# Second folding stage on GpSimd for the FFN layer norm's sum of squares, with the Vector engine's measure step rearranged around it

A Trainium2 kernel in raw Bass, reviewed for correctness before it was run.

## The reference

~~~python
import numpy as np
import jax
import jax.numpy as jnp
def _softmax(x, axis=-1):
    return jax.nn.softmax(x, axis=axis)
def _gelu(x):
    return jax.nn.gelu(x, approximate=True)
def _silu(x):
    return jax.nn.silu(x)
def _sigmoid(x):
    return jax.nn.sigmoid(x)
def _layernorm(x, axis=-1, eps=1e-05):
    m = jnp.mean(x, axis=axis, keepdims=True)
    v = jnp.var(x, axis=axis, keepdims=True)
    return (x - m) / jnp.sqrt(v + eps)
def _scatter_add(tgt, idx, src, axis=0):
    return tgt.at[idx].add(src)
def _segment_sum(src, seg, n):
    return jax.ops.segment_sum(src, seg, n)
kernel_name = 'mk_metaformer_d1_conv_nchw128_r2_545e35'
def setup_inputs(seed: int=0):
    np.random.seed(seed)
    _w = jnp.asarray
    def _rec_inputs():
        import jax
        import jax.numpy as jnp
        _gk = jax.random.key(seed)
        x = -0.000125 + 0.9999 * jax.random.normal(jax.random.fold_in(_gk, 1), (4, 64, 128, 128), jnp.float32)
        return x
    x = _rec_inputs()
    def _L0_conv_setup():
        import jax, jax.numpy as jnp
        import numpy as np
        def _conv1x1(x, W, b):
            return jnp.einsum('oc,bchw->bohw', W, x) + b[None, :, None, None]
        key = jax.random.key(seed)
        ks = jax.random.split(key, 9)
        B, Cin, H, W = (4, 64, 128, 128)
        Ck, Cv = (64, 64)
        s = 0.02
        return {'x': jax.random.normal(ks[0], (B, Cin, H, W), dtype=jnp.float32), 'Wk': jax.random.normal(ks[1], (Ck, Cin), dtype=jnp.float32) * s, 'bk': jax.random.normal(ks[2], (Ck,), dtype=jnp.float32) * s, 'Wq': jax.random.normal(ks[3], (Ck, Cin), dtype=jnp.float32) * s, 'bq': jax.random.normal(ks[4], (Ck,), dtype=jnp.float32) * s, 'Wv': jax.random.normal(ks[5], (Cv, Cin), dtype=jnp.float32) * s, 'bv': jax.random.normal(ks[6], (Cv,), dtype=jnp.float32) * s, 'Wr': jax.random.normal(ks[7], (Cin, Cv), dtype=jnp.float32) * s, 'br': jax.random.normal(ks[8], (Cin,), dtype=jnp.float32) * s, 'head_count': 8}
    _L0_conv_all = _L0_conv_setup()
    _L0_conv_in = {k: v for k, v in _L0_conv_all.items() if k in ('Wk', 'bk', 'Wq', 'bq', 'Wv', 'bv', 'Wr', 'br')}
    del _L0_conv_all
    def _L0_ffn_setup():
        import jax, jax.numpy as jnp
        import numpy as np
        B, N, D, C, E, K = (8, 4096, 64, 64, 8, 2)
        key = jax.random.key(seed)
        k0, k1, k2 = jax.random.split(key, 3)
        x = jax.random.normal(k0, (B, N, D), dtype=jnp.float32)
        router_w = jax.random.normal(k1, (D, E), dtype=jnp.float32) * 0.05
        router_b = jnp.zeros((E,), dtype=jnp.float32)
        expert_w = jax.random.normal(k2, (E, D, C), dtype=jnp.float32) * (1.0 / np.sqrt(D))
        expert_b = jnp.zeros((E, C), dtype=jnp.float32)
        return {'x': x, 'router_w': router_w, 'router_b': router_b, 'expert_w': expert_w, 'expert_b': expert_b}
    _L0_ffn_all = _L0_ffn_setup()
    _L0_ffn_in = {k: v for k, v in _L0_ffn_all.items() if k in ('router_w', 'router_b', 'expert_w', 'expert_b')}
    del _L0_ffn_all
    return {'x': x, 'L0_conv_Wk': _L0_conv_in['Wk'], 'L0_conv_bk': _L0_conv_in['bk'], 'L0_conv_Wq': _L0_conv_in['Wq'], 'L0_conv_bq': _L0_conv_in['bq'], 'L0_conv_Wv': _L0_conv_in['Wv'], 'L0_conv_bv': _L0_conv_in['bv'], 'L0_conv_Wr': _L0_conv_in['Wr'], 'L0_conv_br': _L0_conv_in['br'], 'L0_ffn_router_w': _L0_ffn_in['router_w'], 'L0_ffn_router_b': _L0_ffn_in['router_b'], 'L0_ffn_expert_w': _L0_ffn_in['expert_w'], 'L0_ffn_expert_b': _L0_ffn_in['expert_b']}
def reference(x, L0_conv_Wk, L0_conv_bk, L0_conv_Wq, L0_conv_bq, L0_conv_Wv, L0_conv_bv, L0_conv_Wr, L0_conv_br, L0_ffn_router_w, L0_ffn_router_b, L0_ffn_expert_w, L0_ffn_expert_b):
    import jax
    import jax.numpy as jnp
    def _L0_conv_ref(x, Wk, bk, Wq, bq, Wv, bv, Wr, br, head_count):
        import jax, jax.numpy as jnp
        import numpy as np
        def _conv1x1(x, W, b):
            return jnp.einsum('oc,bchw->bohw', W, x) + b[None, :, None, None]
        B, Cin, H, W = x.shape
        N = H * W
        Ck = Wk.shape[0]
        Cv = Wv.shape[0]
        hk = Ck // head_count
        hv = Cv // head_count
        k = jax.nn.relu(_conv1x1(x, Wk, bk).reshape(B, head_count, hk, N))
        q = jax.nn.relu(_conv1x1(x, Wq, bq).reshape(B, head_count, hk, N))
        v = _conv1x1(x, Wv, bv).reshape(B, head_count, hv, N)
        context = jnp.einsum('bhkn,bhvn->bhkv', k, v)
        attended = jnp.einsum('bhkv,bhkn->bhvn', context, q)
        agg = attended.reshape(B, Cv, H, W)
        return _conv1x1(agg, Wr, br)
    def _L0_ffn_ref(x, router_w, router_b, expert_w, expert_b):
        import jax, jax.numpy as jnp
        import numpy as np
        B, N, D, C, E, K = (8, 4096, 64, 64, 8, 2)
        router_probs = jax.nn.softmax(x @ router_w + router_b, axis=-1)
        top_p, top_i = jax.lax.top_k(router_probs, K)
        top_p = top_p / jnp.sum(top_p, axis=-1, keepdims=True)
        expert_out = jnp.einsum('bnd,edc->bnec', x, expert_w) + expert_b
        gathered = jnp.take_along_axis(expert_out, top_i[..., None], axis=2)
        return jnp.einsum('bnk,bnkc->bnc', top_p, gathered)
    def _gn(v, G=32, eps=1e-05):
        B_, C_, H_, W_ = v.shape
        g = v.reshape(B_, G, C_ // G, H_, W_)
        m = jnp.mean(g, axis=(2, 3, 4), keepdims=True)
        s = jnp.var(g, axis=(2, 3, 4), keepdims=True)
        return ((g - m) / jnp.sqrt(s + eps)).reshape(v.shape)
    def _ln_c(v, eps=1e-06):
        m = jnp.mean(v, axis=1, keepdims=True)
        s = jnp.var(v, axis=1, keepdims=True)
        return (v - m) / jnp.sqrt(s + eps)
    def _ln_t(v, eps=1e-05):
        m = jnp.mean(v, axis=-1, keepdims=True)
        s = jnp.var(v, axis=-1, keepdims=True)
        return (v - m) / jnp.sqrt(s + eps)
    def _to_tokens(v):
        B_, C_, H_, W_ = v.shape
        return v.reshape(B_, C_, H_ * W_).transpose(0, 2, 1)
    def _from_tokens(t, like):
        B_, C_, H_, W_ = like.shape
        return t.transpose(0, 2, 1).reshape(B_, C_, H_, W_)
    x = x + _L0_conv_ref(_ln_c(x), L0_conv_Wk, L0_conv_bk, L0_conv_Wq, L0_conv_bq, L0_conv_Wv, L0_conv_bv, L0_conv_Wr, L0_conv_br, 8)
    t = _to_tokens(x)
    t = t + _L0_ffn_ref(_ln_t(t), L0_ffn_router_w, L0_ffn_router_b, L0_ffn_expert_w, L0_ffn_expert_b)
    x = _from_tokens(t, x)
    return x
_drawn_inputs = setup_inputs
def setup_inputs(seed=0):
    import zlib
    import numpy as np
    out = dict(_drawn_inputs(seed))
    spreads = {'L0_ffn_router_b': (0.0, 0.1), 'L0_ffn_expert_b': (0.0, 0.295)}
    factors = {'L0_conv_br': 3.255}
    for name, (base, spread) in spreads.items():
        noise = np.random.default_rng([zlib.crc32(name.encode()), seed]).standard_normal(out[name].shape)
        drawn = base * np.exp(spread * noise) if base else spread * noise
        out[name] = jnp.asarray(drawn.astype(out[name].dtype))
    for name, factor in factors.items():
        out[name] = (out[name] * factor).astype(out[name].dtype)
    return out
~~~

## The kernel before

This version passed the check below.

Parts that the change does not touch are left out, as marked.

~~~python
from contextlib import ExitStack
import numpy as np
import concourse.bass as bass
from concourse import mybir
ALU = mybir.AluOpType
ACT = mybir.ActivationFunctionType
AX_X = mybir.AxisListType.X
F32 = mybir.dt.float32
F16 = mybir.dt.float16
BF16 = mybir.dt.bfloat16
P = 128
BATCH, C, HW = 4, 64, 128 * 128
HEADS = 8
E = 8
S = 2
NT = 512
NJ = NT // P
TPB = HW // (S * NT)
TILES = BATCH * TPB
GR = NJ * S
SE = S * E
CHUNKS = E // 2 * S
KIND = 8
LO = 2.0 ** -11
EPS_CONV, EPS_FFN = 1e-6, 1e-5
BIG = 1e30
QUAD = 4
QUADS = TPB // QUAD
QJ, QG = QUAD * NJ, QUAD * GR
PAIRS = E // 2
AHEAD_STEPS = 6
AHEAD = 2
NLG = SE + S
# ... lines 34 to 62 left out
def metaformer_block(nc, x, Wk, bk, Wq, bq, Wv, bv, Wr, br, router_w, router_b, expert_w, expert_b,
# ... lines 64 to 66 left out
    with ExitStack() as ctx:
        def sb(name, shape, dt=F32):
            return ctx.enter_context(nc.sbuf_tensor(name, shape, dt))
        def sem(name):
            return ctx.enter_context(nc.semaphore(name))
# ... lines 72 to 75 left out
        same_head, bias_rows = same_head[0:C, :], bias_rows[0:SE, :]
        sel = sb("sel", [P, CHUNKS, P], F16)
        eye16 = sb("eye16", [P, P], F16)
        w_nat = sb("w_nat", [P, 4, P])
        w_cen = sb("w_cen", [P, 3, P])
        w_mean = sb("w_mean", [P, 3])
        wk_bd = sb("wk_bd", [P, P])
        wq_bd = sb("wq_bd", [P, P])
        wvT = sb("wvT", [P, C])
        wrT = sb("wrT", [P, C])
        bk_row = sb("bk_row", [1, 4, C])
        bk_part = sb("bk_part", [1, 2, C], BF16)
        bk_rows = sb("bk_rows", [P, NT // C, C], BF16)
        ones16 = sb("ones16", [P, P], BF16)
        zeros16 = sb("zeros16", [P, P + 1], BF16)
        bq_col = sb("bq_col", [P, 1])
        br_col = sb("br_col", [P, 1])
        bv_row = sb("bv_row", [P, C])
        rb_row = sb("rb_row", [P, E])
        rw_nat = sb("rw_nat", [P, P])
        turn_route = sb("turn_route", [P, P + NLG])
        ew_nat = sb("ew_nat", [P, E // 2, C])
        ew = sb("ew", [P, E // 2, C])
        eb_in = sb("eb_in", [SE, P])
        eb_nat = sb("eb_nat", [P, P])
        eb_left = sb("eb_left", [P, 2, P])
        eb_part = sb("eb_part", [P, 3, P], BF16)
        eb_rows = sb("eb_rows", [P, P], BF16)
        xin = sb("xin", [P, 2, NT])
        xT = sb("xT", [P, 2, NT])
        sq = sb("sq", [P, 2, NT])
        stat = sb("stat", [P, 7, GR])
        xnT = sb("xnT", [P, 2, NJ, P + 1])
        xn = sb("xn", [P, 2, NT])
        keys = sb("keys", [P, 2, NT])
        kept = sb("kept", [P, TPB * NT])
        table_out = sb("table_out", [P, 2])
        s_sb = sb("s_sb", [P, P + 1])
        sT_sb = sb("sT_sb", [P, P])
        ctx_sb = sb("ctx_sb", [P, C])
        ctxT_sb = sb("ctxT_sb", [C, P])
        att = sb("att", [P, P])
        x1 = sb("x1", [P, 2, NT])
        sq_half = sb("sq_half", [P, 2, GR, C // 2])
        lg = sb("lg", [P, TPB * NJ, NLG])
        ssq = sb("ssq", [P, TPB, GR])
        bstat = sb("bstat", [P, 5, TPB * GR])
        gstat = sb("gstat", [P, 6, QG])
        gl = sb("gl", [P, QG, E])
        gd = sb("gd", [P, 2, QG, E])
        gex = sb("gex", [P, QG, E])
        gk = sb("gk", [P, 2, QG, E])
        g2 = sb("g2", [P, QJ, 2, SE])
        gT = sb("gT", [P, QJ, P], F16)
        x1d = sb("x1d", [P, 2, S, NT])
        grows = sb("grows", [P, 2, NT], F16)
        gbs = sb("gbs", [P, PAIRS, NT])
        z = sb("z", [P, CHUNKS, NT])
        osb = sb("osb", [P, 2, NT])
        bank = [ctx.enter_context(nc.psum_tensor(f"bank{i}", [P, NT], F32)) for i in range(8)]
        bA, bB, bC, bD, bE, bF, bG, bH = bank
        attn_bank = [bB, bD]
        gb_bank = [[bC, bE], [bF, bG]]
        out_bank = [bH, bA]
        identity_in = sem("identity_in")
        const_in = sem("const_in")
        cleared = sem("cleared")
        keys_in = sem("keys_in")
        weights_in = sem("weights_in")
        weights_by_pool = sem("weights_by_pool")
        set_dve = sem("set_dve")
        set_pe = sem("set_pe")
        x_in = [sem(f"x_in{i}") for i in range(2)]
        xT_ready = sem("xT_ready")
        xT_copied = sem("xT_copied")
        xT_squared = sem("xT_squared")
        stat_own = sem("stat_own")
        norm_own = sem("norm_own")
        dev_root = sem("dev_root")
        norm_done = sem("norm_done")
        xn_ready = sem("xn_ready")
        xn_copied = sem("xn_copied")
        k_ready = sem("k_ready")
        k_done = sem("k_done")
        q_ready = sem("q_ready")
        q_done = sem("q_done")
        sum_done = sem("sum_done")
        fin_pe = sem("fin_pe")
        fin_dve = sem("fin_dve")
        attn_ready = sem("attn_ready")
        x1_done = sem("x1_done")
        x1_kept = sem("x1_kept")
        routed = sem("routed")
        x1_squared = sem("x1_squared")
        lg_copied = sem("lg_copied")
        half_summed = sem("half_summed")
        ssq_done = sem("ssq_done")
        dev_done = sem("dev_done")
        gate_dve = sem("gate_dve")
        exp_done = sem("exp_done")
        high_done = sem("high_done")
        low_done = sem("low_done")
        x1d_in = [sem(f"x1d_in{i}") for i in range(2)]
        gT_ready = sem("gT_ready")
        grows_done = sem("grows_done")
        gb_ready = [sem(f"gb_ready{s}") for s in range(S)]
        gb_copied = sem("gb_copied")
        z_dve = sem("z_dve")
        z_pool = sem("z_pool")
        prod_done = sem("prod_done")
        out_done = sem("out_done")
        stored = [sem(f"stored{i}") for i in range(2)]
        credit = {norm_done: 2, sum_done: 2, q_ready: 2, routed: 4, x1_kept: 2, x1_done: 2, ssq_done: 2, half_summed: 2,
                  out_done: 2, grows_done: 2, xT_squared: 1, xn_copied: 1, k_done: 1, q_done: 1, x1_squared: 1,
                  lg_copied: 1, gT_ready: 1, stored[0]: 16, stored[1]: 16,
                  z_dve: PAIRS, gb_copied: PAIRS, z_pool: PAIRS, prod_done: CHUNKS, gb_ready[0]: 2 * PAIRS, low_done: 2}
        credit = {s.name: n for s, n in credit.items()}
        N_FIN_PE, N_FIN_DVE, N_STAT, N_DEV = 4, 6, 9, 7
        N_GATE = 20
        N_SET_KQ, N_SET_V, N_SET_KEYS, N_SET_DVE = 11, 14, 23, 38
        N_KEYS_IN, N_LOADS, N_POOL_LOADS = S * 2 + 1, S * 2 + 2, S * 4 + 1
        def done(eng, signal, n, more=0):
            eng.wait_ge(signal, n + (more + credit.get(signal.name, 0)))
        def give_credit(eng, *signals):
            for s in signals:
                eng.sem_inc(s, credit[s.name])
        z_done = [z_dve, z_pool]
        gates_read = [z_dve, gb_copied]
        block = ctx.enter_context(nc.Block())
        @block.sync
        def _(sp):
            def load_x(b, i, u):
                for s in range(S):
                    sp.dma_start(xin[C * s:C * s + C, u, :], x_t[b, s, :, i, :]).then_inc(x_in[u], 16)
            def spread(i, u):
                for s in range(S):
                    for d in range(2):
                        sp.dma_start(x1d[C * d:C * d + C, u, s, :],
                                     kept[C * s:C * s + C, bass.ds(i * NT, NT)]).then_inc(x1d_in[u], 16)
            def store(b, i, u):
                for s in range(S):
                    sp.dma_start(o_t[b, s, :, i, :], osb[C * s:C * s + C, u, :]).then_inc(stored[u], 16)
            give_credit(sp, *stored)
            sp.dma_start(k32[:, :], const32).then_inc(identity_in, 16)
            for u in range(2):
                load_x(0, u, u)
            sp.wait_ge(cleared, 1)
            for s in range(S):
                rows = slice(C * s, C * s + C)
                sp.dma_start(w_nat[rows, 0, rows], Wk).then_inc(keys_in, 16)
                sp.dma_start(w_nat[rows, 1, rows], Wq).then_inc(keys_in, 16)
            sp.dma_start(bk_row[0:1, 0, :], bk.rearrange("(a c) -> a c", a=1)).then_inc(keys_in, 16)
            for s in range(S):
                rows = slice(C * s, C * s + C)
                sp.dma_start(bq_col[rows, :], bq.rearrange("(c a) -> c a", a=1)).then_inc(weights_in, 16)
                sp.dma_start(br_col[rows, :], br.rearrange("(c a) -> c a", a=1)).then_inc(weights_in, 16)
# ... lines 232 to 236 left out
            def batch(b, has_next):
# ... lines 238 to 245 left out
                with sp.Fori(0, TPB // 2 - 1) as pair:
                    i = 2 * pair
                    for u in range(2):
                        done(sp, x1_done, b * TPB + i + u + 1)
                        load_x(b, i + u + 2, u)
                done(sp, x1_kept, b * TPB + 2)
                for u in range(2):
                    spread(u, u)
                done(sp, x1_kept, b * TPB + TPB)
                if has_next:
                    for u in range(2):
                        load_x(b + 1, u, u)
                with sp.Fori(0, TPB // 2 - 1) as pair:
                    i = 2 * pair
                    for u in range(2):
                        t = b * TPB + i + u
                        for s in range(S):
                            done(sp, z_done[s], t * PAIRS + PAIRS)
                        spread(i + u + 2, u)
                        done(sp, out_done, t + 1)
                        store(b, i + u, u)
                for u in range(2):
                    if has_next:
                        done(sp, xT_ready, b * TPB + TPB + u + 1)
                        load_x(b + 1, u + 2, u)
                    done(sp, out_done, b * TPB + TPB - 1 + u)
                    store(b, TPB - 2 + u, u)
            for u in range(2):
                done(sp, xT_ready, u + 1)
                load_x(0, u + 2, u)
            with sp.Fori(0, BATCH - 1) as b:
                batch(b, True)
            batch(BATCH - 1, False)
            for u in range(2):
                done(sp, stored[u], 16 * S * TILES // 2)
        def over_experts(a):
            return a.unsqueeze(2).to_broadcast([P, QG, E])
        def by_half(a):
            return a.rearrange("p (a s) e -> p a s e", s=S)
        def of_channels(a):
            return a.rearrange("p (g c) -> p g c", c=C)
        part_tiles = [slice(0, QUAD), slice(QUAD, 2 * QUAD), slice(2 * QUAD, TPB)]
        PARTS = len(part_tiles)
        def part_groups(part):
            return slice(part_tiles[part].start * GR, part_tiles[part].stop * GR)
        def gT_kinds(k0, copies):
            return gT[:, :, k0 * SE:(k0 + copies) * SE].rearrange("p a (k r) -> p a k r", k=copies)
        def gate_copies(kind, copies):
            return g2[:, :, kind, :].unsqueeze(2).to_broadcast([P, QJ, copies, SE])
        @block.gpsimd
        def _(pool):
            for tile in (w_nat, rw_nat, eb_in):
                pool.memset(tile[:], 0.0).then_inc(cleared, 1)
            give_credit(pool, z_pool, half_summed)
            pool.wait_ge(cleared, 3)
            for s in range(S):
                rows = slice(C * s, C * s + C)
                pool.dma_start(w_nat[0:C, 2, rows], Wv).then_inc(weights_by_pool, 16)
                pool.dma_start(rw_nat[rows, E * s:E * s + E], router_w).then_inc(weights_by_pool, 16)
                pool.dma_start(ew_nat[rows, :, :], expert_w.rearrange("(p a) d c -> a d p c", a=2)[s]
                               ).then_inc(weights_by_pool, 16)
                pool.dma_start(eb_in[E * s:E * s + E, rows], expert_b).then_inc(weights_by_pool, 16)
            pool.dma_start(w_nat[0:C, 3, 0:C], Wr).then_inc(weights_by_pool, 16)
            def products(b, i, u):
                t = b * TPB + i + u
                pool.wait_ge(x1d_in[u], b * (32 * TPB) + i * 32 + 64)
                for j in range(PAIRS):
                    c = j * S + 1
                    done(pool, gb_copied, t * PAIRS + j + 1)
                    done(pool, prod_done, t * CHUNKS, c + 1 - CHUNKS)
                    pool.tensor_tensor(z[:, c, :], gbs[:, j, :], x1d[:, u, 1, :], ALU.mult).then_inc(z_pool, 1)
            with pool.Fori(0, BATCH) as b:
                with pool.Fori(0, TPB // 2) as pair:
                    for u in range(2):
                        t = b * TPB + 2 * pair + u
                        done(pool, x1_squared, t + 1)
                        done(pool, ssq_done, t, -1)
                        pool.tensor_tensor(sq_half[:, u], of_channels(sq[:, u, :])[:, :, 0:C // 2],
                                           of_channels(sq[:, u, :])[:, :, C // 2:C], ALU.add).then_inc(half_summed, 1)
                with pool.Fori(0, TPB // 2) as pair:
                    for u in range(2):
                        products(b, 2 * pair, u)
        @block.scalar
        def _(act):
            give_credit(act, x1_kept, grows_done, gb_copied, xT_squared, xn_copied, k_done, q_done, x1_squared, low_done)
            def take_x(t, u):
                act.wait_ge(xT_ready, t + 1)
                done(act, norm_done, t, -1)
                nc.scalar.copy(xT[:, u, :], bD[:, :]).then_inc(xT_copied, 1)
                nc.scalar.activation(sq[:, u, :], bD[:, :], ACT.Square, scale=C ** -0.5).then_inc(xT_squared, 1)
            def root(t):
                act.wait_ge(stat_own, t * N_STAT + 6)
                nc.scalar.activation(stat[:, 6, :], stat[:, 3, :], ACT.Sqrt).then_inc(norm_own, 1)
            def take_xn(t, u):
                act.wait_ge(xn_ready, t + 1)
                done(act, q_ready, t, -1)
                nc.scalar.copy(xn[:, u, :], bB[:, :]).then_inc(xn_copied, 1)
            def batch(b, has_next):
                t0 = b * TPB
                def take_keys(t, u):
                    act.wait_ge(k_ready, t + 1)
                    done(act, sum_done, t, -1)
                    nc.scalar.activation(keys[:, u, :], bC[:, :], ACT.Relu).then_inc(k_done, 1)
                def take_queries(i, u):
                    done(act, q_ready, t0 + i + u + 1)
                    nc.scalar.activation(kept[:, bass.ds((i + u) * NT, NT)], bH[:, :], ACT.Relu,
                                         bias=bq_col[:, 0:1]).then_inc(q_done, 1)
                with act.Fori(0, TPB // 2 - 1) as pair:
                    i = 2 * pair
                    for u in range(2):
                        take_x(t0 + i + u + 2, u)
                        take_keys(t0 + i + u, u)
                        take_queries(i, u)
                        root(t0 + i + u + 2)
                        take_xn(t0 + i + u + 1, 1 - u)
                take_keys(t0 + TPB - 2, 0)
                take_xn(t0 + TPB - 1, 1)
                take_keys(t0 + TPB - 1, 1)
                take_queries(TPB - 2, 0)
                take_queries(TPB - 2, 1)
                def keep(i, u):
                    t = t0 + i + u
                    done(act, x1_done, t + 1)
                    done(act, attn_ready, t + 1)
                    nc.scalar.copy(kept[:, bass.ds((i + u) * NT, NT)], x1[:, u, :]).then_inc(x1_kept, 1)
                    done(act, half_summed, t, -1)
                    for k, half in enumerate((bA, bC)):
                        done(act, routed, 2 * t + k + 1)
                        both = half[:, 0:2 * (P + NLG)].rearrange("p (j n) -> p j n", j=2)
                        ins = nc.scalar.activation(sq[:, u, 2 * k * P:2 * (k + 1) * P].rearrange("p (j n) -> p j n", j=2),
                                                   both[:, :, 0:P], ACT.Square, scale=C ** -0.5)
                        if k == 1:
# ... lines 378 to 408 left out
                def copy_gates(t, *js):
                    for j in js:
                        act.wait_ge(gb_ready[1], t * PAIRS + j + 1)
                        done(act, z_pool, t * PAIRS, j + 1 - PAIRS)
                        nc.scalar.copy(gbs[:, j, :], gb_bank[1][j % 2][:, :]).then_inc(gb_copied, 1)
                with act.Fori(0, QUAD // 2) as pair:
# ... lines 415 to 469 left out
        def _(dve):
# ... lines 471 to 476 left out
            def newton(out, root, variance, work):
                return [lambda: dve.scalar_tensor_tensor(work[0], root, -0.5, root, ALU.mult, ALU.mult),
                        lambda: dve.tensor_tensor(work[1], work[0], variance, ALU.mult),
                        lambda: dve.scalar_tensor_tensor(out, work[1], 1.5, root, ALU.add, ALU.mult)]
            def sum_x(t, u):
                own = t * N_STAT
                dve.wait_ge(xT_copied, t + 1)
                dve.tensor_reduce(stat[:, 0, :], xT[:, u, :].rearrange("p (g c) -> p g c", c=C),
                                  AX_X, ALU.add).then_inc(stat_own, 1)
                dve.wait_ge(stat_own, own + 1)
                dve.scalar_tensor_tensor(stat[:, 1, :], stat[:, 0, :], 1.0 / C ** 2, stat[:, 0, :],
                                         ALU.mult, ALU.mult).then_inc(stat_own, 1)
            def vary_x(t, u):
                own = t * N_STAT
                done(dve, xT_squared, t + 1)
                dve.tensor_reduce(stat[:, 2, :], sq[:, u, :].rearrange("p (g c) -> p g c", c=C),
                                  AX_X, ALU.add).then_inc(stat_own, 1)
                dve.wait_ge(stat_own, own + 3)
                dve.tensor_tensor(stat[:, 3, :], stat[:, 2, :], stat[:, 1, :], ALU.subtract).then_inc(stat_own, 1)
                dve.wait_ge(stat_own, own + 4)
                dve.tensor_scalar(stat[:, 4, :], stat[:, 3, :], 0.0, EPS_CONV, ALU.max, ALU.add).then_inc(stat_own, 1)
                dve.wait_ge(stat_own, own + 5)
                dve.reciprocal(stat[:, 3, :], stat[:, 4, :]).then_inc(stat_own, 1)
# ... lines 500 to 502 left out
            def normalise(t, u):
                own = t * N_STAT
                dve.wait_ge(norm_own, t + 1)
                for k, step in enumerate(newton(stat[:, 5, :], stat[:, 6, :], stat[:, 4, :], (stat[:, 0, :], stat[:, 1, :]))):
                    if k:
                        dve.wait_ge(stat_own, own + 6 + k)
                    step().then_inc(stat_own, 1)
                dve.wait_ge(stat_own, own + N_STAT)
                done(dve, sum_done, t, -1)
                dve.tensor_tensor(xnT[:, u, :, 0:P].rearrange("p j (s c) -> p j s c", s=S),
                                  xT[:, u, :].rearrange("p (j s c) -> p j s c", j=NJ, s=S),
                                  stat[:, 5, :].rearrange("p (j s) -> p j s", s=S).unsqueeze(3)
                                  .to_broadcast([P, NJ, S, C]), ALU.mult).then_inc(norm_done, 1)
            give_credit(dve, norm_done, x1_done, ssq_done, out_done, z_dve, lg_copied)
            then(dve.memset(ones16[:, :], 1.0), False)
            then(dve.memset(zeros16[:, :], 0.0), False)
# ... lines 519 to 525 left out
            def less_mean(k, rows, width):
                then(dve.tensor_reduce(w_mean[0:rows, k:k + 1], w_nat[0:rows, k, 0:width], AX_X, ALU.add))
                then(dve.tensor_scalar(w_mean[0:rows, k:k + 1], w_mean[0:rows, k:k + 1], -1.0 / C, None, ALU.mult))
                if k < 2:
                    then(dve.scalar_tensor_tensor(w_cen[:, k, :], same_half, w_mean[:, k:k + 1], w_nat[:, k, :],
                                                  ALU.mult, ALU.add))
                else:
                    then(dve.tensor_scalar(w_cen[0:C, k, :], w_nat[0:C, k, :], w_mean[0:C, k:k + 1], None, ALU.add))
            dve.wait_ge(keys_in, 16 * N_KEYS_IN)
            less_mean(0, P, P)
# ... lines 536 to 557 left out
            then(dve.tensor_copy(turn_route[:, P:P + SE], bA[:, P:P + SE]), False)
            then(dve.tensor_copy(turn_route[:, P + SE:P + NLG], half_mean), False)
            then(dve.tensor_copy(eb_nat[:, :], bA[:, 0:P]))
            then(dve.tensor_copy(eb_part[:, 0, :], eb_nat[:, :]))
            then(dve.tensor_tensor(eb_left[:, 0, :], eb_nat[:, :], eb_part[:, 0, :], ALU.subtract))
            then(dve.tensor_copy(eb_part[:, 1, :], eb_left[:, 0, :]))
            then(dve.tensor_tensor(eb_left[:, 1, :], eb_left[:, 0, :], eb_part[:, 1, :], ALU.subtract))
            then(dve.tensor_copy(eb_part[:, 2, :], eb_left[:, 1, :]))
            then(dve.tensor_scalar(eb_left[:, 0, :], eb_part[:, 0, :], part_scale[:, 0:1], None, ALU.mult))
            then(dve.scalar_tensor_tensor(eb_left[:, 1, :], eb_part[:, 1, :], part_scale[:, 1:2],
                                          eb_left[:, 0, :], ALU.mult, ALU.add))
            then(dve.scalar_tensor_tensor(eb_rows[:, :], eb_part[:, 2, :], part_scale[:, 2:3],
                                          eb_left[:, 1, :], ALU.mult, ALU.add))
            assert n_set[0] == N_SET_DVE
            def batch(b, has_next):
                t0 = b * TPB
                with dve.Fori(0, TPB // 2 - 1) as pair:
                    for u in range(2):
                        t = t0 + 2 * pair + u + 2
                        measure_x(t, u)
                        normalise(t, u)
                dve_f, pe_f = b * N_FIN_DVE, b * N_FIN_PE
                done(dve, sum_done, t0 + TPB)
                dve.tensor_copy(s_sb[:, :], bE[:, 0:P + 1]).then_inc(fin_dve, 1)
                dve.wait_ge(fin_pe, pe_f + 1)
                dve.tensor_tensor(sT_sb[:, :], bF[:, 0:P], same_half, ALU.mult).then_inc(fin_dve, 1)
                dve.wait_ge(fin_pe, pe_f + 2)
                dve.scalar_tensor_tensor(ctx_sb[:, :], bv_row[:, :], s_sb[:, P:P + 1], bG[:, 0:C],
                                         ALU.mult, ALU.add).then_inc(fin_dve, 1)
                dve.wait_ge(fin_pe, pe_f + 3)
                dve.tensor_tensor(ctxT_sb[:, :], bF[0:C, 0:P], same_head, ALU.mult).then_inc(fin_dve, 1)
                dve.wait_ge(fin_pe, pe_f + 4)
                dve.tensor_copy(att[0:C, 0:C], bG[0:C, 0:C]).then_inc(fin_dve, 1)
                dve.tensor_copy(att[C:P, C:P], bG[C:P, 0:C]).then_inc(fin_dve, 1)
                def residual(h, u):
                    t = t0 + h * 2 + u
                    dve.wait_ge(attn_ready, t + 1)
                    dve.wait_ge(x_in[u], b * (32 * TPB) + h * 32 + (16 * TPB + 32))
                    done(dve, routed, 2 * t, -2)
                    done(dve, x1_kept, t, -1)
                    dve.scalar_tensor_tensor(x1[:, u, :], attn_bank[u][:, :], br_col[:, 0:1], xin[:, u, :],
                                             ALU.add, ALU.add).then_inc(x1_done, 1)
                def measure(t, i, u, *between):
                    for step in between:
                        step()
                    done(dve, half_summed, t + 1)
                    dve.tensor_reduce(ssq[:, i + u, :], sq_half[:, u], AX_X, ALU.add).then_inc(ssq_done, 1)
                def deviations(part):
                    g = part_groups(part)
                    tiles = part_tiles[part]
                    n = PARTS * b + part
                    mean = lg[:, tiles.start * NJ:tiles.stop * NJ, SE:NLG]
                    k = [0]
                    def step(fn):
                        def run():
                            if k[0] == 4:
                                dve.wait_ge(dev_root, n + 1)
                            elif k[0]:
                                dve.wait_ge(dev_done, n * N_DEV + k[0])
                            else:
                                done(dve, ssq_done, t0 + tiles.stop)
                                done(dve, lg_copied, t0 + tiles.stop)
                            k[0] += 1
                            fn().then_inc(dev_done, 1)
                        return run
                    steps = [
                        lambda: dve.tensor_tensor(bstat[:, 0, g].rearrange("p (a s) -> p a s", s=S), mean, mean,
                                                  ALU.mult),
                        lambda: dve.tensor_tensor(bstat[:, 1, g], ssq[:, tiles, :].rearrange("p t g -> p (t g)"),
                                                  bstat[:, 0, g], ALU.subtract),
                        lambda: dve.tensor_scalar(bstat[:, 2, g], bstat[:, 1, g], 0.0, EPS_FFN, ALU.max, ALU.add),
                        lambda: dve.reciprocal(bstat[:, 0, g], bstat[:, 2, g]),
                        *newton(bstat[:, 3, g], bstat[:, 4, g], bstat[:, 2, g], (bstat[:, 1, g], bstat[:, 0, g]))]
                    assert len(steps) == N_DEV
                    return [step(fn) for fn in steps]
                def gate_steps(q, part, issued=0):
                    n = b * QUADS + q
                    own = n * N_GATE
                    first = first_wins.unsqueeze(1).to_broadcast([P, QG, E])
                    kinds = g2[:, :, :, :].rearrange("p a k (s e) -> p a k s e", s=S)
                    over_dev = by_half(over_experts(bstat[:, 3, bass.ds(q * QG, QG)]))
                    k = [issued]
                    def step(fn):
                        def run():
                            if k[0]:
                                dve.wait_ge(gate_dve, own + k[0])
                            k[0] += 1
                            fn().then_inc(gate_dve, 1)
                        return run
                    def choose():
# ... lines 648 to 665 left out
                    def lowest(j):
                        return lambda: dve.tensor_reduce(gstat[:, 1, :], gk[:, j], AX_X, ALU.max)
                    def mask(j):
                        return lambda: dve.tensor_tensor(gk[:, j], gk[:, j], over_experts(gstat[:, 1, :]),
                                                         ALU.is_equal)
                    steps = [
                        scale,
                        lambda: dve.tensor_tensor(gl[:, :, :], gl[:, :, :],
                                                  rb_row[:, :].unsqueeze(1).to_broadcast([P, QG, E]), ALU.add),
                        lambda: dve.tensor_reduce(gstat[:, 0, :], gl[:, :, :], AX_X, ALU.max),
                        lambda: dve.tensor_tensor(gd[:, 0], gl[:, :, :], over_experts(gstat[:, 0, :]), ALU.subtract),
                        tied(0), lowest(0), mask(0),
                        lambda: dve.scalar_tensor_tensor(gd[:, 1], gk[:, 0], -BIG, gd[:, 0], ALU.mult, ALU.add),
                        lambda: dve.tensor_reduce(gstat[:, 2, :], gd[:, 1], AX_X, ALU.max),
                        lambda: dve.tensor_tensor(gd[:, 1], gd[:, 1], over_experts(gstat[:, 2, :]), ALU.subtract),
                        tied(1), lowest(1), mask(1),
                        lambda: dve.tensor_tensor(gk[:, 0], gk[:, 0], gk[:, 1], ALU.add),
                        choose,
                        lambda: dve.tensor_scalar(gstat[:, 3, :], gstat[:, 5, :], 1.0, None, ALU.add),
                        lambda: dve.reciprocal(gstat[:, 4, :], gstat[:, 3, :]),
                        gate,
                        lambda: dve.tensor_tensor(kinds[:, :, 0], kinds[:, :, 1], over_dev, ALU.mult),
                        left]
                    assert len(steps) == N_GATE
                    return [step(fn) for fn in steps]
                def product(h, u, j, *between):
                    t = t0 + h * 2 + u
                    if j == 0:
# ... lines 694 to 697 left out
                    dve.tensor_tensor(z[:, c, :], gb_bank[0][j % 2][:, :], x1d[:, u, 0, :],
                                      ALU.mult).then_inc(z_dve, 1)
                    for step in between:
                        step()
                def result(h, u, *between):
                    t = t0 + h * 2 + u
                    done(dve, prod_done, t * CHUNKS + CHUNKS)
                    done(dve, stored[u], b * (16 * TPB) + h * 32)
                    dve.tensor_tensor(osb[:, u, :], out_bank[u][:, :], kept[:, bass.ds(h * (2 * NT) + u * NT, NT)],
                                      ALU.add).then_inc(out_done, 1)
                    for step in between:
                        step()
                def rest_of_tile(h, u, steps):
                    product(h, u, 2, *steps[0])
# ... lines 712 to 722 left out
                g, f = gate_steps(0, 0), gate_steps(1, 1)[0:AHEAD_STEPS]
                between = [first[0:4], first[4:] + g[0:1], g[1:4], g[4:7], g[7:10], g[10:13], second[0:4] + g[13:14],
                           g[14:17], g[17:19] + second[4:5], second[5:] + g[19:], f[0:3], f[3:]]
                assert len(between) == TPB - QUAD
                for i in range(QUAD, TPB):
                    if i + 1 < TPB:
                        residual((i + 1) // 2, (i + 1) % 2)
                    measure(t0 + i, i - i % 2, i % 2, *between[i - QUAD])
                product(0, 0, 0, *others[0:4])
                product(0, 0, 1, *others[4:])
# ... lines 733 to 757 left out
        def _(pe):
            def turned(dst, src, identity, step=P):
                for j in range(NJ):
                    ins = pe.transpose(dst[:, j * P:(j + 1) * P], src[:, j * step:j * step + P], identity)
                return ins
            give_credit(pe, sum_done, q_ready, routed, prod_done, gT_ready, gb_ready[0])
            def turn_x(b, h, u):
                pe.wait_ge(x_in[u], b * (32 * TPB) + h * 32 + 32)
                done(pe, xT_squared, b * TPB + h * 2 + u)
                turned(bD, xin[:, u, :], eye).then_inc(xT_ready, 1)
            def turn_back(t, u):
                done(pe, norm_done, t + 1)
                done(pe, xn_copied, t)
                for j in range(NJ):
                    ins = pe.transpose(bB[:, j * P:(j + 1) * P], xnT[:, u, j, 0:P], eye)
                ins.then_inc(xn_ready, 1)
            def batch(b, has_next):
# ... lines 775 to 784 left out
                def make_queries(t, u):
                    done(pe, q_done, t)
                    pe.matmul(bH[:, :], wq_bd[:, :], xn[:, u, :], start=True, stop=True).then_inc(q_ready, 1)
                def sums(t, u, last):
                    done(pe, k_done, t + 1)
                    for j in range(NJ):
                        ins = pe.matmul(bE[:, 0:P + 1], keys[:, u, j * P:(j + 1) * P], xnT[:, u, j, :],
                                        start=False, stop=(last and j == NJ - 1), skip_group_check=True)
                    ins.then_inc(sum_done, 1)
                done(pe, out_done, t0, -1)
                pe.matmul(bE[:, 0:P + 1], ones16[:, :], zeros16[:, :], start=True, stop=False, skip_group_check=True)
# ... lines 796 to 824 left out
                def attend(t, i, u):
                    done(pe, x1_done, t, -1)
                    pe.matmul(attn_bank[u][:, :], att[:, :], kept[:, bass.ds(i * NT, NT)],
                              start=True, stop=True).then_inc(attn_ready, 1)
                def route(t, u):
                    done(pe, x1_done, t + 1)
                    done(pe, x1_squared, t)
                    done(pe, lg_copied, t)
                    for j in range(NJ):
# ... lines 834 to 836 left out
                        if j % 2 == 1:
                            ins.then_inc(routed, 1)
                done(pe, q_done, t0 + TPB)
                done(pe, out_done, t0)
# ... lines 841 to 862 left out
                def experts(h, u, has_next=True, beside={}):
# ... lines 864 to 867 left out
                    for j in range(PAIRS):
# ... lines 869 to 875 left out
                        for s in range(S):
                            done(pe, z_done[s], t * PAIRS + j + 1)
                            pe.matmul(out_bank[u][C * s:C * s + C, :], ew[:, j, :], z[:, j * S + s, :], start=False,
                                      stop=(j == PAIRS - 1), skip_group_check=True).then_inc(prod_done, 1)
                done(pe, x1_done, t0 + TPB)
                turn_gates(0, 0)
                route(t0 + TPB - 1, 1)
# ... lines 883 to 923 left out
_INS = ['x', 'L0_conv_Wk', 'L0_conv_bk', 'L0_conv_Wq', 'L0_conv_bq', 'L0_conv_Wv', 'L0_conv_bv', 'L0_conv_Wr',
        'L0_conv_br', 'L0_ffn_router_w', 'L0_ffn_router_b', 'L0_ffn_expert_w', 'L0_ffn_expert_b']
_OUTS = [((BATCH, C, 128, 128), 'float32')]
def kernel(**inputs):
# ... lines 928 to 934 left out
    for name, a in [(n, inputs[n]) for n in _INS] + list(const.items()):
        a = _np.ascontiguousarray(a)
        arrays[f"in_{name}_dram"] = a
        args.append(nc.dram_tensor(f"in_{name}_dram", a.shape, _mybir.dt.from_np(a.dtype), kind="ExternalInput").ap())
    for i, (shape, dtype) in enumerate(_OUTS):
        dt = _mybir.dt.from_np(_np.dtype(dtype))
        args.append(nc.dram_tensor(f"out_{i}_dram", shape, dt, kind="ExternalOutput").ap())
# ... lines 942 to 946 left out
~~~

## The change

The sum of squares for the FFN's layer norm ends in a Vector `tensor_reduce` over 32 values per group. The change lets GpSimd fold once more, from halves in a now single `sq_half` into quarters in a double-buffered `sq_quarter`, so the Vector engine reduces 16 values per group. A new semaphore, `quarter_summed`, carries the handover. `measure` now runs one interleaved step before its reduce and the others after it, so the longer GpSimd chain is covered and the result is still taken early.

~~~diff
--- before.py
+++ after.py
@@ -115,9 +115,10 @@
         ctx_sb = sb("ctx_sb", [P, C])
         ctxT_sb = sb("ctxT_sb", [C, P])
         att = sb("att", [P, P])
         x1 = sb("x1", [P, 2, NT])
-        sq_half = sb("sq_half", [P, 2, GR, C // 2])
+        sq_half = sb("sq_half", [P, GR, C // 2])
+        sq_quarter = sb("sq_quarter", [P, 2, GR, C // 4])
         lg = sb("lg", [P, TPB * NJ, NLG])
         ssq = sb("ssq", [P, TPB, GR])
         bstat = sb("bstat", [P, 5, TPB * GR])
         gstat = sb("gstat", [P, 6, QG])
@@ -168,8 +169,9 @@
         routed = sem("routed")
         x1_squared = sem("x1_squared")
         lg_copied = sem("lg_copied")
         half_summed = sem("half_summed")
+        quarter_summed = sem("quarter_summed")
         ssq_done = sem("ssq_done")
         dev_done = sem("dev_done")
         gate_dve = sem("gate_dve")
         exp_done = sem("exp_done")
@@ -184,9 +186,9 @@
         z_pool = sem("z_pool")
         prod_done = sem("prod_done")
         out_done = sem("out_done")
         stored = [sem(f"stored{i}") for i in range(2)]
-        credit = {norm_done: 2, sum_done: 2, q_ready: 2, routed: 4, x1_kept: 2, x1_done: 2, ssq_done: 2, half_summed: 2,
+        credit = {norm_done: 2, sum_done: 2, q_ready: 2, routed: 4, x1_kept: 2, x1_done: 2, ssq_done: 2, half_summed: 2, quarter_summed: 2,
                   out_done: 2, grows_done: 2, xT_squared: 1, xn_copied: 1, k_done: 1, q_done: 1, x1_squared: 1,
                   lg_copied: 1, gT_ready: 1, stored[0]: 16, stored[1]: 16,
                   z_dve: PAIRS, gb_copied: PAIRS, z_pool: PAIRS, prod_done: CHUNKS, gb_ready[0]: 2 * PAIRS, low_done: 2}
         credit = {s.name: n for s, n in credit.items()}
@@ -295,9 +297,9 @@
         @block.gpsimd
         def _(pool):
             for tile in (w_nat, rw_nat, eb_in):
                 pool.memset(tile[:], 0.0).then_inc(cleared, 1)
-            give_credit(pool, z_pool, half_summed)
+            give_credit(pool, z_pool, half_summed, quarter_summed)
             pool.wait_ge(cleared, 3)
             for s in range(S):
                 rows = slice(C * s, C * s + C)
                 pool.dma_start(w_nat[0:C, 2, rows], Wv).then_inc(weights_by_pool, 16)
@@ -318,11 +320,14 @@
                 with pool.Fori(0, TPB // 2) as pair:
                     for u in range(2):
                         t = b * TPB + 2 * pair + u
                         done(pool, x1_squared, t + 1)
+                        pool.tensor_tensor(sq_half[:, :, :], of_channels(sq[:, u, :])[:, :, 0:C // 2],
+                                           of_channels(sq[:, u, :])[:, :, C // 2:C], ALU.add).then_inc(half_summed, 1)
+                        done(pool, half_summed, t + 1)
                         done(pool, ssq_done, t, -1)
-                        pool.tensor_tensor(sq_half[:, u], of_channels(sq[:, u, :])[:, :, 0:C // 2],
-                                           of_channels(sq[:, u, :])[:, :, C // 2:C], ALU.add).then_inc(half_summed, 1)
+                        pool.tensor_tensor(sq_quarter[:, u], sq_half[:, :, 0:C // 4], sq_half[:, :, C // 4:C // 2],
+                                           ALU.add).then_inc(quarter_summed, 1)
                 with pool.Fori(0, TPB // 2) as pair:
                     for u in range(2):
                         products(b, 2 * pair, u)
         @block.scalar
@@ -597,12 +602,14 @@
                     done(dve, x1_kept, t, -1)
                     dve.scalar_tensor_tensor(x1[:, u, :], attn_bank[u][:, :], br_col[:, 0:1], xin[:, u, :],
                                              ALU.add, ALU.add).then_inc(x1_done, 1)
                 def measure(t, i, u, *between):
-                    for step in between:
+                    for step in between[0:1]:
                         step()
-                    done(dve, half_summed, t + 1)
-                    dve.tensor_reduce(ssq[:, i + u, :], sq_half[:, u], AX_X, ALU.add).then_inc(ssq_done, 1)
+                    done(dve, quarter_summed, t + 1)
+                    dve.tensor_reduce(ssq[:, i + u, :], sq_quarter[:, u], AX_X, ALU.add).then_inc(ssq_done, 1)
+                    for step in between[1:]:
+                        step()
                 def deviations(part):
                     g = part_groups(part)
                     tiles = part_tiles[part]
                     n = PARTS * b + part
~~~

## The check

The check is the build for the chip, then a run in the instruction-level simulator with its race detector on. The run must end, and the outputs must be finite and agree with the reference within bounds. The ways it can end:

A. it passes
B. a data race: two accesses to the same memory (SBUF, PSUM or DRAM) that nothing orders, a PSUM bank conflict among them
C. a semaphore race: a wait that different increments can meet, or an increment or clear that is not ordered with a wait and can change what the wait sees
D. deadlock or hang: instructions wait on each other for ever, whether the build finds the cycle, the simulator stops, or the run times out
E. NaN or inf turns up in an output or on the way
F. wrong values: finite, but they differ from the reference by more than the check allows
G. a read of memory that was never written or still holds another tile's data, or an access out of bounds
H. the build refuses the kernel: no space, an operand or instruction that the hardware rules do not allow, or a check of the builder such as low-precision accumulation
I. the chip stops the program with an error

## The review, before the run

**Vector order in `measure` (deadlock risk).** Only `between[0:1]` now runs before the wait on `quarter_summed`; the other steps follow the reduce. That wait needs the quarter fold, the half fold, and ScalarE's Square of the same tile. A cycle would need ScalarE or TensorE to wait, ahead of tile i's Square or route, for a step in `between[i-QUAD][1:]`.
- The first deviation root needs `first[0:4]`, issued around tile 4, and its consumer `first[4]` runs at tile 5, still ahead of that tile's reduce. A ScalarE root placed after `keep` of tile 4 is safe. One placed before it would hang.
- The second part has steps 0–3 at tile 10 and step 4 at tile 12.
- Gate step 18 falls at tile 12 and step 19 at tile 13.
- On TensorE, `turn_gates(0, 0)` precedes the route of tile 15. It needs quad 0's gates, whose last step is issued after reduce 13 and so before reduce 15.
- Relative order among the steps is unchanged, so `dev_done` and `gate_dve` counts are the same.

The ScalarE placement is not shown. The spacing of one tile or more between producer and consumer suggests its operations follow the `keep` of the producing tile. This place deserves the least trust.

**`sq_half`, now one buffer.**
- Read after write: GpSimd waits `done(pool, half_summed, t + 1)`, which is value t+3. With credit 2 that means t+1 halves complete, including tile t's.
- Write after read: half t+1 overwrites what quarter t reads, with no semaphore between them. Both run on GpSimd, on the same partitions. The Trainium skill's "GPSIMD Engine Reference" says each core keeps its own 16 partitions and starts the next instruction after finishing its share, so the overwrite follows the read. The stale-read hazard there needs a different core's partitions.
- The old code has a comparable case on the Vector engine. The `xnT` multiply of tile t reads `stat[:, 5, :]`, and `newton` of tile t+1 rewrites it with no wait on that multiply's `norm_done`. Program order was accepted there, though with waits on later Vector increments in between.

**`sq_quarter`, two slots.** GpSimd waits `done(pool, ssq_done, t, -1)`, value t+1, so t-1 reduces are complete. Those cover tile t-2, the last user of slot u. The Vector engine waits `quarter_summed` at t+3, so quarter t has landed.

**`sq`.** ScalarE still waits `done(act, half_summed, t, -1)`, and that increment is still on the instruction that reads `sq`. Reuse by the next batch that depends on `ssq_done` and `dev_done` stays ordered, because quarter t is issued only after half t is known complete.

**Semaphore counts.**
- `quarter_summed` gets credit 2 from `give_credit(pool, ...)`, then one increment per tile over 4 × 16 = 64 tiles, all from GpSimd, so no other increment can meet the wait.
- `half_summed` keeps its 64 increments plus 2.
- At t = 0 GpSimd needs `ssq_done` ≥ 1, which the Vector engine's credit meets. At t = 1 it needs 2, also met.
- Half t no longer waits on `ssq_done`, which only loosens the pipeline. One extra semaphore is far from the limit.

**Shapes and space.**
- GR = 8. `sq_half` takes 8·32·4 = 1024 bytes per partition and `sq_quarter` 2·8·16·4 = 1024, which together equal the old 2048.
- Both slices of `sq_half` are [128, 8, 16], as is `sq_quarter[:, u]`. The reduce gives [128, 8] for `ssq[:, i + u, :]`.
- All operands are fp32 in SBUF, so GpSimd touches no PSUM.

**Uninitialised reads.** All 32 columns of each group in `sq_half` are written before the quarter fold, and all 16 of `sq_quarter` before the reduce.

**Numerics.** The same 64 non-negative terms are added in fp32 in a slightly different tree. The variance clamp and epsilon are unchanged.

**`ssq`.** The reduce comes earlier relative to the steps. First-part deviations read tiles 0–3, second-part 4–7 from tile 10 on, and third-part after the loop, each behind an `ssq_done` wait.

Chances: A 82%, B 6%, C 1%, D 7%, E 0.5%, F 1.5%, G 0.5%, H 1%, I 0.5%.

Forecast: A

## The result

The version failed with a data race.

~~~text
RaceCondition: Single-core race (core 0)
WRITE(sq_half) without proper synchronization with prior op READ(sq_half) which is Pool instruction #19, but this WRITE is only synchronized with Pool instructions through #18.
Prior Instruction I-632 :  PL TensorTensor wait:S[ssq_done]>=R[Pool_tmp_629] out=[dt.float32@sq_quarter_set:[[256, 128], [1, 128]]] in=[dt.float32@sq_half_set:[[256, 128], [32, 8], [1, 16]], dt.float32@sq_half_set+16:[[256, 128], [32, 8], [1, 16]]] op=AluOpType.add  update:S[quarter_summed]++1
Current Instruction I-634 :  PL TensorTensor wait:S[x1_squared]>=R[Pool_tmp_626] out=[dt.float32@sq_half_set:[[256, 128], [1, 256]]] in=[dt.float32@sq_set+512:[[1024, 128], [64, 8], [1, 32]], dt.float32@sq_set+544:[[1024, 128], [64, 8], [1, 32]]] op=AluOpType.add  update:S[half_summed]++1
~~~

## The repair

A later version passed the same check. Against the failing version:

~~~diff
--- before.py
+++ after.py
@@ -110,19 +110,19 @@
         keys = sb("keys", [P, 2, NT])
         kept = sb("kept", [P, TPB * NT])
         table_out = sb("table_out", [P, 2])
         s_sb = sb("s_sb", [P, P + 1])
         sT_sb = sb("sT_sb", [P, P])
         ctx_sb = sb("ctx_sb", [P, C])
         ctxT_sb = sb("ctxT_sb", [C, P])
         att = sb("att", [P, P])
         x1 = sb("x1", [P, 2, NT])
-        sq_half = sb("sq_half", [P, GR, C // 2])
+        sq_half = sb("sq_half", [P, 2, GR, C // 2])
         sq_quarter = sb("sq_quarter", [P, 2, GR, C // 4])
         lg = sb("lg", [P, TPB * NJ, NLG])
         ssq = sb("ssq", [P, TPB, GR])
         bstat = sb("bstat", [P, 5, TPB * GR])
         gstat = sb("gstat", [P, 6, QG])
         gl = sb("gl", [P, QG, E])
         gd = sb("gd", [P, 2, QG, E])
         gex = sb("gex", [P, QG, E])
         gk = sb("gk", [P, 2, QG, E])
@@ -315,23 +315,24 @@
                     c = j * S + 1
                     done(pool, gb_copied, t * PAIRS + j + 1)
                     done(pool, prod_done, t * CHUNKS, c + 1 - CHUNKS)
                     pool.tensor_tensor(z[:, c, :], gbs[:, j, :], x1d[:, u, 1, :], ALU.mult).then_inc(z_pool, 1)
             with pool.Fori(0, BATCH) as b:
                 with pool.Fori(0, TPB // 2) as pair:
                     for u in range(2):
                         t = b * TPB + 2 * pair + u
                         done(pool, x1_squared, t + 1)
-                        pool.tensor_tensor(sq_half[:, :, :], of_channels(sq[:, u, :])[:, :, 0:C // 2],
+                        done(pool, quarter_summed, t, -1)
+                        pool.tensor_tensor(sq_half[:, u], of_channels(sq[:, u, :])[:, :, 0:C // 2],
                                            of_channels(sq[:, u, :])[:, :, C // 2:C], ALU.add).then_inc(half_summed, 1)
                         done(pool, half_summed, t + 1)
                         done(pool, ssq_done, t, -1)
-                        pool.tensor_tensor(sq_quarter[:, u], sq_half[:, :, 0:C // 4], sq_half[:, :, C // 4:C // 2],
+                        pool.tensor_tensor(sq_quarter[:, u], sq_half[:, u, :, 0:C // 4], sq_half[:, u, :, C // 4:C // 2],
                                            ALU.add).then_inc(quarter_summed, 1)
                 with pool.Fori(0, TPB // 2) as pair:
                     for u in range(2):
                         products(b, 2 * pair, u)
         @block.scalar
         def _(act):
             give_credit(act, x1_kept, grows_done, gb_copied, xT_squared, xn_copied, k_done, q_done, x1_squared, low_done)
             def take_x(t, u):
                 act.wait_ge(xT_ready, t + 1)
~~~

## Which parts matter

Each of these was run through the same check:

- only the part of the repair at lines 119 to 119 (from `sq_half = sb("sq_half", [P, GR, C // 2])`) of the failing version: was refused by the build ("AssertionError: tensor_tensor free size mismatch: AP[0] has 512 elements per partition, AP[1] has 256 elements per partition /   line 949, in kernel: metaformer_block(nc, *args) /   line 297, in metaformer_block: @block.gpsimd")
- only the part of the repair at lines 324 to 324 (from `pool.tensor_tensor(sq_half[:, :, :], of_channels(sq[:, u, :])[:, :, 0:`) of the failing version: was refused by the build ("AssertionError: tensor_tensor free size mismatch: AP[0] has 32 elements per partition, AP[1] has 256 elements per partition /   line 950, in kernel: metaformer_block(nc, *args) /   line 297, in metaformer_block: @block.gpsimd")
- only the part of the repair at lines 328 to 328 (from `pool.tensor_tensor(sq_quarter[:, u], sq_half[:, :, 0:C // 4], sq_half[`) of the failing version: was refused by the build ("IndexError: too many indices for AP: access pattern is 3-dimensional, but 4 were indexed /   line 949, in kernel: metaformer_block(nc, *args) /   line 297, in metaformer_block: @block.gpsimd")
- the repair without its part at lines 119 to 119 (from `sq_half = sb("sq_half", [P, GR, C // 2])`) of the failing version: was refused by the build ("AssertionError: tensor_tensor free size mismatch: AP[0] has 32 elements per partition, AP[1] has 256 elements per partition /   line 950, in kernel: metaformer_block(nc, *args) /   line 297, in metaformer_block: @block.gpsimd")
- the repair without its part at lines 324 to 324 (from `pool.tensor_tensor(sq_half[:, :, :], of_channels(sq[:, u, :])[:, :, 0:`) of the failing version: was refused by the build ("AssertionError: tensor_tensor free size mismatch: AP[0] has 512 elements per partition, AP[1] has 256 elements per partition /   line 949, in kernel: metaformer_block(nc, *args) /   line 297, in metaformer_block: @block.gpsimd")
- the repair without its part at lines 328 to 328 (from `pool.tensor_tensor(sq_quarter[:, u], sq_half[:, :, 0:C // 4], sq_half[`) of the failing version: was refused by the build ("IndexError: slice (Some(0), Some(16), None) for dimension 2 is out of range [0, 8] for [128, 2, 8, 32] /   line 950, in kernel: metaformer_block(nc, *args) /   line 297, in metaformer_block: @block.gpsimd")

## Why

The fault is the reuse of the single buffer `sq_half` on GpSimd. For each tile t the loop issues two folds:

- The half fold, `pool.tensor_tensor(sq_half[:, :, :], ...)`, writes the whole buffer and increments `half_summed`.
- The quarter fold reads `sq_half` into `sq_quarter[:, u]` and increments `quarter_summed`.

The half fold of tile t+1 then overwrites what the quarter fold of tile t reads. Only a wait or an explicit drain that reaches quarter t's completion orders the two, and for the reported pair the printed GpSimd waits give none.

Its waits between the two half folds are these:

- `done(pool, half_summed, t + 1)` sits before quarter t and proves nothing on GpSimd later than half t complete.
- `done(pool, ssq_done, t, -1)` also sits before quarter t. Its value t+1, less a credit of 2, means t-1 reduces, so tiles up to t-2.
- `done(pool, x1_squared, ...)` for tile t+1 sits before the next half fold. ScalarE's Square of tile t+1 is gated by `done(act, half_summed, t, -1)` in its own t, which covers halves up to t-1.

Only the Vector engine waits on `quarter_summed`, so another route would have to pass through reduce t. In the printed loop `residual` of tile i+1 is issued before `measure` of tile i. `x1_done` for t+1 therefore does not imply reduce t.

The message matches. I-632 writes `sq_quarter_set` without an offset, which is u = 0. I-634 reads `sq_set+512`, which is u = 1 because NT is 512. They are the quarter fold of one tile and the half fold of the next, within one trip of the `pair` loop. The prior read is Pool #19, and the write is synchronised only through #18. That fits half t as the last Pool instruction GpSimd has waited for. Which trip it was is not settled.

The repair gives `sq_half` two slots, indexes both folds by `u`, and puts `done(pool, quarter_summed, t, -1)` ahead of the half fold. That value is t+1. Less the credit of 2, it means t-1 quarters complete, tiles 0 to t-2. Tile t-2 is the last reader of slot u, so the overwrite is truly ordered behind the read. Quarter t-1 may still be in flight, but it reads the other slot. This cures the hazard.

The runs of parts show only that the shape and the two index changes must go together, since every partial version was refused by the build over shapes or indices. The added wait was never run without the slot change, nor the slot change without the wait.

Two slots alone may satisfy the checker. Half t-1 comes after quarter t-2 in Pool order, and GpSimd has already waited on half t-1. "Through #18" reads like a watermark over program order. This is not run.

A smaller repair that follows from this reading keeps one buffer and adds `done(pool, quarter_summed, t)` before the half fold. Its value t+2 means quarters up to t-1 are complete, and at t = 0 the credit meets it. Not run.

The reordered `measure`, the credit of 2, the `quarter_summed` handover and the `sq_quarter` slots all stay in the passing version. So none of them is enough to cause the failure.

## On a chip

No harm on a chip is shown. The Trainium skill's "GPSIMD Engine Reference" says each core serves its own 16 partitions and starts the next Pool instruction once its share of the last is finished; both folds cover the same partitions, so that account points to the overwrite following the read. The page's measured hazard is a read of partitions another core wrote, it does not measure this write after a read, and no chip run is shown.

## The review in hindsight

The review found the exact place and then closed it: "half t+1 overwrites what quarter t reads, with no semaphore between them", followed by "so the overwrite follows the read". It took program order on one engine as enough for a check that includes a race detector. How the cores behave was used to answer a question about what the checker counts as ordered.

The code gave a warning. `done(pool, half_summed, t + 1)` has GpSimd wait for its own previous instruction, on the same partitions, so the author did not rely on program order for the read after the write. The write after the read deserved the same question.

The supporting analogy also broke down. For `stat[:, 5, :]` the review itself noted "though with waits on later Vector increments in between". Such a wait is what GpSimd lacks between quarter t and half t+1, since its only self-wait in the loop comes before quarter t. The difference was noted and passed over.

The review named the unshown ScalarE placement, on which its case for the order of steps in `measure` rested, as least trusted and gave B 6%. That reordering is unchanged in the version that passed.

## What to carry to other kernels

When a double buffer becomes a single one, recheck the write after the read even if both instructions run on the same engine. Under this race detector a same-engine overwrite failed because no wait reached the increment of the earlier reader or of a later compute instruction on that engine. Take the semaphore values the engine has waited for before the overwrite, with what they imply through other engines, and see whether they cover the reader: a wait placed before the reader cannot. When a stage is added, give its intermediate buffer a wait in both directions, one for the data and one for the slot being free.
